# A change to a kernel

A Trainium2 kernel in raw Bass. Each change is traced through the code before it is run; then its result is given, and at the end why.

## The inputs

From the reference program:

~~~python
kernel_name = 'mk_hybrid_d1_jaxref_r4_a3fcd7'
~~~

The reference program's inputs, by name, type and shape:

~~~text
L0_attn_a_hidden_states: float32 [8, 512, 256]
L0_attn_a_Wq: float32 [256, 256]
L0_attn_a_bq: float32 [256]
L0_attn_a_Wk: float32 [256, 256]
L0_attn_a_bk: float32 [256]
L0_attn_a_Wv: float32 [256, 256]
L0_attn_a_bv: float32 [256]
L0_attn_a_Wo: float32 [256, 256]
L0_attn_a_bo: float32 [256]
L0_attn_b_conv_w: float32 [256, 1, 4]
L0_attn_b_conv_b: float32 [256]
L0_attn_b_x_proj_dt_w: float32 [64, 256]
L0_attn_b_dt_proj_w: float32 [256, 64]
L0_attn_b_dt_proj_b: float32 [256]
L0_attn_b_B_proj_w: float32 [16, 256]
L0_attn_b_C_proj_w: float32 [16, 256]
L0_attn_b_A_log: float32 [256, 16]
L0_attn_b_D_param: float32 [256]
L0_ffn_router_w: float32 [256, 8]
L0_ffn_w1: float32 [8, 256, 512]
L0_ffn_w3: float32 [8, 256, 512]
L0_ffn_w2: float32 [8, 512, 256]
~~~

## The kernel

This version passes the check below. Parts that the changes do not touch are left out, as marked.

~~~python
from contextlib import ExitStack
import concourse.bass as bass
from concourse import mybir
F32 = mybir.dt.float32
BF16 = mybir.dt.bfloat16
I32 = mybir.dt.int32
ALU = mybir.AluOpType
ACT = mybir.ActivationFunctionType
AX = mybir.AxisListType
P = 128
B, S, H = 8, 512, 256
NH, HD = 16, 16
T = B * S
NT = T // P
QT = S // P
HC = H // P
# ... lines 17 to 30 left out
RB = 8
NS, RANK, TAPS = 16, 64, 4
BCR = 2 * NS
# ... lines 34 to 46 left out
def rows(v, n):
    return v.rearrange("(a n) -> a n", a=1).to_broadcast([P, n])
def build_attention(nc, sems, x, cf, cb, d, eps, way, rest, x_rest):
# ... lines 50 to 56 left out
    with ExitStack() as ctx:
        def sb(name, shape, dt=F32):
            return ctx.enter_context(nc.sbuf_tensor(name, shape, dt))
        def ps(name, shape):
            return ctx.enter_context(nc.psum_tensor(name, shape, F32))
        used = []
        def sem(name):
            used.append(sems.enter_context(nc.semaphore(name)))
            return used[-1]
# ... lines 66 to 75 left out
        xT = sb("at_xT", [P, HC, S])
        qk32 = sb("qk32", [P, 4, S])
        parts = sb("parts", [P, SPLITS, 4, S], BF16)
        KS = [sb(f"KS{i}", [MROWS, NH, S], BF16) for i in range(2)]
        QS = [sb(f"QS{i}", [MROWS, NH, S], BF16) for i in range(2)]
        V = [sb(f"V{i}", [P, QT, NH, HG]) for i in range(2)]
        rowmax = sb("rowmax", [P, QT, NH])
        m32 = sb("m32", [NH, S])
        mparts = sb("mparts", [NH, SPLITS, S], BF16)
        probs = [sb(f"probs{i}", [P, PTW]) for i in range(2)]
        recip = sb("recip", [P, 2, QT, 4])
        oT = sb("oT", [P, S])
        attn = sb("attn", [P, QT, H])
        attnT = sb("attnT", [P, HC, S])
        scr = nc.dram_tensor("qk_parts", [2, SPLITS, 4, P, S], BF16).ap()
# ... lines 91 to 134 left out
        def schedule(eng, norm, project, values, maxima, attend):
            for b in range(2):
                norm(b)
                project(b, b)
                values(b, b)
            maxima(0, 0)
            attend(0, 0, True, True)
            with eng.Fori(0, (B - 4) // 2) as it:
                for par in range(2):
                    attend(2 * it + 1 + par, 1 - par, True, True)
            attend(B - 3, 1, True, True)
            attend(B - 2, 0, True, False)
            attend(B - 1, 1, False, False)
# ... lines 148 to 159 left out
        def _(sp):
# ... lines 161 to 167 left out
            def store_parts(b, par):
                split, read = b + 1, 16 * 12 * (b - 1)
                sp.compute_val(read)
                sp.wait_ge(qk_part3, split)
# ... lines 172 to 201 left out
            schedule(sp, norm, project, values, maxima, attend)
        @block.gpsimd
        def _(pool):
# ... lines 205 to 221 left out
            schedule(pool, norm, project, values, maxima, attend)
            way.scatter(pool, B - 1, (B - 1) % 2)
        @block.scalar
        def _(act):
# ... lines 226 to 230 left out
            def turned(b):
                for c in range(HC):
                    act.wait_ge(xT_psum, HC * b + c + 1)
                    nc.scalar.copy(xT[:, c, :], misc[1 - c][:, :]).then_inc(xT_ready, 1)
# ... lines 235 to 253 left out
            def second_part(b):
                act.wait_ge(m_rest1, b + 1)
                nc.scalar.copy(mparts[:, 1, :], m32[:, :]).then_inc(m_part2, 1)
# ... lines 257 to 259 left out
            def group_out(b, g):
# ... lines 261 to 263 left out
                nc.scalar.copy(oT[:, :], O[:, :]).then_inc(oT_evac, 1)
            def attend(b, par, nxt, more):
                for h in range(NH):
                    if h >= 2:
                        act.wait_ge(pv_done, NH * b + h - 1)
                    elif not isinstance(b, int) or b >= 1:
# ... lines 270 to 294 left out
                for c in range(HC):
                    act.wait_ge(aT_psum, HC * b + c + 1)
                    nc.scalar.copy(attnT[:, c, :], misc[1 - c][:, :]).then_inc(aT_evac, 1)
            nc.scalar.preload_act_table_set(LN_EXP)
            act.wait_ge(w_in, 16 * NW)
            schedule(act, norm, project, values, maxima, attend)
# ... lines 301 to 303 left out
        def _(dve):
# ... lines 305 to 315 left out
            def normalize(b):
# ... lines 317 to 319 left out
                for i in range(QT):
                    last = nc.vector.tensor_scalar(xh[:, i, :], x[:, QT * b + i, :], mv[:, i, 0:1], rstd[:, i:i + 1],
                                                   ALU.subtract, ALU.mult)
                last.then_inc(xh_ready, 1)
            def values(b, par):
                if not isinstance(b, int) or b >= 2:
                    dve.wait_ge(pv_done, NH * (b - 1))
                for n in range(2):
                    dve.wait_ge(v_psum, 2 * b + n + 1)
                    nc.vector.tensor_tensor(
                        V[par][:, 2 * n:2 * n + 2, :, 0:HD],
                        misc[1 - n][:, :].rearrange("p (i h e) -> p i h e", i=2, h=NH),
                        vbias[:, :].rearrange("p (a h e) -> p a h e", a=1, h=NH).to_broadcast([P, 2, NH, HD]),
                        ALU.add).then_inc(v_evac, 1)
# ... lines 334 to 338 left out
            def split(b, step):
# ... lines 340 to 342 left out
                elif step == 1:
# ... lines 344 to 351 left out
            def project(b, par):
                for step in range(3):
                    split(b, step)
# ... lines 355 to 357 left out
            def group(b, g):
# ... lines 359 to 365 left out
                nc.vector.tensor_tensor(a, o[:, :, :, 0:HD],
                                        recip[:, g % 2].rearrange("p i (h a) -> p i h a", a=1).to_broadcast([P, QT, 4, HD]),
                                        ALU.mult).then_inc(o_read, 1)
            def attend(b, par, nxt, more):
                for h in range(NH):
# ... lines 371 to 377 left out
                    if more and h in SPLIT_SLOTS:
                        split(b + 2, SPLIT_SLOTS.index(h))
# ... lines 380 to 391 left out
                for n in range(2):
# ... lines 393 to 395 left out
                    nc.vector.tensor_tensor(xb, xb, pair, ALU.add).then_inc(wo_evac, 1)
                    dve.wait_ge(wo_evac, 2 * b + n + 1)
                    nc.vector.tensor_tensor(
                        xb, xb, obias[:, :].rearrange("p (a e) -> p a e", a=1).to_broadcast([P, 2, H]),
                        ALU.add).then_inc(wo_sum, 1)
# ... lines 401 to 409 left out
            schedule(dve, norm, project, values, maxima, attend)
# ... lines 411 to 416 left out
        def _(pe):
# ... lines 418 to 479 left out
            def scores(b, par, h, ahead):
                for n, kts in enumerate(((0,), (1,), (2, 3))):
# ... lines 482 to 486 left out
                    for kt in kts:
                        w = S - kt * P
                        nc.tensor.matmul(sc[n][:, at:at + w], KS[par][:, h, kt * P:(kt + 1) * P], QS[par][:, h, kt * P:S],
# ... lines 490 to 493 left out
            def weigh(b, par, h, ahead):
# ... lines 495 to 498 left out
                for kt in range(QT):
                    if kt == 1:
                        ahead(1)
                    last = nc.tensor.matmul(O[r, kt * P:S], V[par][:, kt, h, :], probs[h % 2][:, KOFF[kt]:KOFF[kt] + S - kt * P],
                                            start=kt == 0, stop=kt == QT - 1, skip_group_check=True)
                last.then_inc(pv_done, 1)
            def turn_heads(b, g, more):
# ... lines 506 to 511 left out
                elif g >= 2:
# ... lines 513 to 518 left out
            def attend(b, par, nxt, more):
                pe.wait_ge(m_stacked, 16 * SPLITS * (b + 1))
                for h in range(NH):
# ... lines 522 to 539 left out
                    if not isinstance(b, int) or b >= 1:
# ... lines 541 to 548 left out
                        if h == 4:
                            way.count(pe, b - 1)
# ... lines 551 to 576 left out
            schedule(pe, norm, project, values, maxima, attend)
# ... lines 578 to 580 left out
            way.count(pe, B - 1)
    return used + way.used
class Router:
    CHOOSE, PLACE = 12, 9
    def __init__(self, nc, keep_sems, keep, tag, x, cf, eps, zero, xs, scattered):
        def sb(name, shape, dt=F32):
            return keep.enter_context(nc.sbuf_tensor(f"{tag}_{name}", shape, dt))
        self.tag, self.zero, self.scattered = tag, zero, scattered
        self.router = sb("router", [P, HC, E])
        self.slots = [sb(f"slots{c}", [P, NT], I32) for c in range(2)]
        self.weights = [sb(f"weights{c}", [P, NT]) for c in range(2)]
# ... lines 592 to 594 left out
        self.slotr = sb("slotr", [P, 2, NT])
        self.gap = sb("gap", [P, NT])
        self.router_in, self.step_end, self.pads_ready, self.gap_ready, self.ratio_ready = (
            keep_sems.enter_context(nc.semaphore(f"{tag}_{name}"))
# ... lines 599 to 607 left out
        self.tiles = cf[:, CF_TB:CF_TB + MTILES * E].rearrange("p (t e) -> p t e", e=E)
    def begin(self, sems, ctx, turn_banks, logit_bank, xT=None):
        nc = self.nc
        def sb(name, shape, dt=F32):
            return ctx.enter_context(nc.sbuf_tensor(f"{self.tag}_{name}", shape, dt))
        def sem(name):
            self.used.append(sems.enter_context(nc.semaphore(f"{self.tag}_{name}")))
            return self.used[-1]
# ... lines 616 to 623 left out
        self.xT = sb("xT", [P, HC, S]) if xT is None else xT
# ... lines 625 to 629 left out
        self.both = sb("both", [P, QT, E])
# ... lines 631 to 650 left out
    def end(self, ctx):
        nc = self.nc
        def sb(name, shape, dt=F32):
            return ctx.enter_context(nc.sbuf_tensor(f"{self.tag}_{name}", shape, dt))
        self.gap1 = sb("gap1", [P, NT])
# ... lines 656 to 662 left out
        self.cmp = sb("cmp", [P, 2, NT, E - 1])
        self.less = sb("less", [P, 2, NT])
# ... lines 665 to 678 left out
    def normalize(self, dve, r, par):
# ... lines 680 to 682 left out
        for i in range(QT):
            last = nc.vector.tensor_scalar(self.xh[par][:, i, :], self.x[:, QT * r + i, :], self.mv[:, i, 0:1],
                                           self.rstd[:, i:i + 1], ALU.subtract, ALU.mult)
# ... lines 686 to 689 left out
    def choose(self, dve, r):
# ... lines 691 to 696 left out
        def over_e(a):
            return a.rearrange("p (t a) -> p t a", a=1).to_broadcast([P, QT, E])
        dve.wait_ge(self.routed, r + 1)
        then(nc.vector.tensor_copy(self.lg[:, :, :], self.logit_bank[:, 0:QT * E].rearrange("p (t e) -> p t e", e=E)))
        for c in range(2):
            then(nc.vector.tensor_reduce(self.top[c][:, :], self.lg[:, :, :], AX.X, ALU.max))
            then(nc.vector.tensor_tensor(self.tmp[:, :, :], self.lg[:, :, :], over_e(self.top[c][:, :]), ALU.is_equal))
            then(nc.vector.tensor_tensor(self.tmp[:, :, :], self.tmp[:, :, :], self.iota, ALU.mult))
            then(nc.vector.tensor_reduce(self.pick[:, :], self.tmp[:, :, :], AX.X, ALU.min))
            then(nc.vector.tensor_tensor(self.hot[c][:, :, :], self.iota, over_e(self.pick[:, :]), ALU.is_equal))
            if c == 0:
                then(nc.vector.scalar_tensor_tensor(out=self.lg[:, :, :], in0=self.hot[0][:, :, :], scalar=-BIG,
                                                    in1=self.lg[:, :, :], op0=ALU.mult, op1=ALU.add))
        assert k == self.CHOOSE
        nc.vector.tensor_tensor(self.both[:, :, :], self.hot[0][:, :, :], self.hot[1][:, :, :], ALU.add).then_inc(self.both_ready, 1)
        nc.vector.tensor_tensor(self.gap[:, bass.ds(QT * r, QT)], self.top[1][:, :], self.top[0][:, :],
                                ALU.subtract).then_inc(self.gap_ready, 1)
    def place(self, dve, r, par):
# ... lines 715 to 723 left out
        then(nc.vector.tensor_tensor_scan(self.run[:, :, :].rearrange(flat), self.fresh, self.total[:, :, :].rearrange(flat), 0.0,
                                          ALU.mult, ALU.add))
        then(nc.vector.tensor_tensor(self.run[:, :, :], self.run[:, :, :],
                                     self.free[:, :].rearrange("p (e a) -> p e a", a=1).to_broadcast([P, E, QT]), ALU.add))
        then(nc.vector.tensor_copy(self.free[:, :], self.run[:, :, QT - 1]))
        then(nc.vector.tensor_tensor(self.run[:, :, :], self.run[:, :, :], self.total[:, :, :], ALU.subtract))
        ins = nc.vector.tensor_tensor(self.place_[:, :, :], self.logit_bank[:, 128:128 + QT * E].rearrange("p (t e) -> p t e", e=E),
                                      self.run[:, :, :].rearrange("p e t -> p t e"), ALU.add)
        ins.then_inc(self.placed, 1)
        dve.wait_ge(self.placed, r + 1)
        for c in range(2):
            then(nc.vector.tensor_tensor(self.tmp[:, :, :], self.hot[c][:, :, :], self.place_[:, :, :], ALU.mult))
            then(nc.vector.tensor_reduce(self.slotf[:, c, :], self.tmp[:, :, :], AX.X, ALU.add))
        assert k == self.CHOOSE + self.PLACE
        nc.vector.tensor_copy(self.slot_now[par][:, :, :], self.slotf[:, :, :]).then_inc(self.slot_ready, 1)
        for c in range(2):
            nc.vector.tensor_scalar(self.slotr[:, c, bass.ds(QT * r, QT)], self.slotf[:, c, :], 0.0, None, ALU.add)
    def finish_dve(self, dve):
        nc = self.nc
        done = 1
        def then(ins):
            nonlocal done
            done += 1
            ins.then_inc(self.step_end, 1)
            dve.wait_ge(self.step_end, done)
        then(nc.vector.tensor_tensor(self.padf[:, :], self.free[:, :], self.part.to_broadcast([P, E]), ALU.add))
        nc.vector.tensor_copy(self.pads[:, :], self.padf[:, :]).then_inc(self.pads_ready, 1)
        then(nc.vector.tensor_tensor(self.padded[:, :], self.free[:, :], self.region, ALU.subtract))
        then(nc.vector.tensor_scalar(self.padded[:, :], self.padded[:, :], 1.0 / P, (P - 1) / (2.0 * P), ALU.mult, ALU.add))
        then(nc.vector.tensor_scalar(self.padded[:, :], self.padded[:, :], MAGIC, MAGIC, ALU.add, ALU.subtract))
        then(nc.vector.tensor_scalar(self.padded[:, :], self.padded[:, :], float(P), None, ALU.mult))
        then(nc.vector.tensor_tensor_scan(self.ends[:, :], self.ones[:, 0:E], self.padded[:, :], 0.0, ALU.mult, ALU.add))
        then(nc.vector.tensor_tensor(self.tcmp[:, :, :], self.tiles,
                                     self.ends[:, :].rearrange("p (a e) -> p a e", a=1).to_broadcast([P, MTILES, E]), ALU.is_ge))
        then(nc.vector.tensor_reduce(self.tsum[:, :], self.tcmp[:, :, :], AX.X, ALU.add))
        then(nc.vector.tensor_scalar(self.tile_expert[:, :], self.tsum[:, :], float(E - 1), None, ALU.min))
        then(nc.vector.tensor_scalar(self.delta[:, :], self.padded[:, :], -1.0, float(CAP), ALU.mult, ALU.add))
        shape = [P, 2, NT, E - 1]
        then(nc.vector.tensor_tensor(self.cmp[:, :, :, :], self.slotr[:, :, :].rearrange("p c (t a) -> p c t a", a=1).to_broadcast(shape),
                                     self.region[:, 1:E].rearrange("p (a b e) -> p a b e", a=1, b=1).to_broadcast(shape), ALU.is_ge))
        then(nc.vector.tensor_tensor(self.cmp[:, :, :, :], self.cmp[:, :, :, :],
                                     self.delta[:, 0:E - 1].rearrange("p (a b e) -> p a b e", a=1, b=1).to_broadcast(shape), ALU.mult))
        then(nc.vector.tensor_reduce(self.less[:, :, :], self.cmp[:, :, :, :], AX.X, ALU.add))
        for c in range(2):
            then(nc.vector.tensor_tensor(self.slots[c][:, :], self.slotr[:, c, :], self.less[:, c, :], ALU.subtract))
        then(nc.vector.scalar_tensor_tensor(out=self.delta[:, E - 1:E], in0=self.ends[:, E - 1:E], scalar=-float(ROUTED),
                                            in1=self.delta[:, E - 1:E], op0=ALU.add, op1=ALU.add))
        then(nc.vector.tensor_tensor(self.tcmp[:, :, :], self.tcmp[:, :, :],
                                     self.delta[:, :].rearrange("p (a e) -> p a e", a=1).to_broadcast([P, MTILES, E]), ALU.mult))
        then(nc.vector.tensor_reduce(self.tsum[:, :], self.tcmp[:, :, :], AX.X, ALU.add))
        then(nc.vector.tensor_tensor(self.tile_row[:, :], self.tsum[:, :], self.tiles[:, :, 0], ALU.add))
        dve.wait_ge(self.ratio_ready, 1)
        then(nc.vector.tensor_scalar(self.gap1[:, :], self.gap[:, :], 1.0, None, ALU.add))
        then(nc.vector.reciprocal(self.weights[0][:, :], self.gap1[:, :]))
        then(nc.vector.tensor_tensor(self.weights[1][:, :], self.gap[:, :], self.weights[0][:, :], ALU.mult))
# ... lines 779 to 784 left out
    def turned_out(self, act, r):
        for c in range(HC):
            act.wait_ge(self.turned, HC * r + c + 1)
            self.nc.scalar.copy(self.xT[:, c, :], self.turn_banks[c][:, :]).then_inc(self.xT_ready, 1)
# ... lines 789 to 805 left out
    def count(self, pe, r):
        pe.wait_ge(self.both_ready, r + 1)
        b = self.both[:, :, :].rearrange("p t e -> p (t e)")
        self.nc.tensor.matmul(self.logit_bank[:, 128:128 + QT * E], self.earlier, b, start=True, stop=True)
        self.nc.tensor.matmul(self.logit_bank[:, 256:256 + QT * E], self.ones, b, start=True, stop=True).then_inc(self.counted, 1)
    def _tick(self, n):
        return self.nc.gpsimd.tensor_tensor(self.tick[:, n:n + 1], self.part, self.part, ALU.mult)
# ... lines 813 to 826 left out
    def finish_pool(self, pool):
# ... lines 828 to 831 left out
        pool.wait_ge(self.scattered, 16 * (2 * NT + E))
def build_experts(nc, sems, tag, cf, weights, weights_in, w_in, xs, ys, tile_expert, tile_row, stored):
    ident = cf[:, CF_ID:CF_ID + P]
    w1, w3, w2 = weights
    with ExitStack() as ctx:
        def sb(name, shape, dt=F32):
            return ctx.enter_context(nc.sbuf_tensor(f"{tag}_{name}", shape, dt))
        def ps(name, shape):
            return ctx.enter_context(nc.psum_tensor(f"{tag}_{name}", shape, F32))
        def sem(name):
            return sems.enter_context(nc.semaphore(f"{tag}_{name}"))
# ... lines 843 to 893 left out
        def _(act):
            nc.scalar.preload_act_table(ACT.Silu)
            def copy_x(t, par):
                act.wait_ge(x_turned, t + 1)
                nc.scalar.copy(xT[par][:, :, :], xT_p[:, 0:HC * P].rearrange("p (c t) -> p c t", c=HC)).then_inc(xT_ready, 1)
            def tile(t, par, more=True):
# ... lines 900 to 904 left out
                nc.scalar.copy(hT[par][:, :, :], hT_p[:, :, :]).then_inc(hT_ready, 1)
# ... lines 906 to 912 left out
        def _(dve):
# ... lines 914 to 916 left out
            def gated(t, par):
                dve.wait_ge(up_done, t + 1)
                dve.wait_ge(silu_done, t + 1)
                nc.vector.tensor_tensor(hid[par][:, :], gate[par][:, :], up_p[par][:, :], ALU.mult).then_inc(hid_ready, 1)
# ... lines 921 to 924 left out
            def round_(it):
                for n in range(LB):
# ... lines 927 to 930 left out
                    elif not isinstance(it, int):
# ... lines 932 to 997 left out
class Gather:
    def __init__(self, nc, sems, ctx, tag, x, ys, way, fetched):
        self.nc, self.x, self.ys, self.way, self.fetched = nc, x, ys, way, fetched
        self.got = ctx.enter_context(nc.sbuf_tensor(f"{tag}_got", [P, RB, 2, H], F32))
        self.first = sems.enter_context(nc.semaphore(f"{tag}_first"))
        self.added = sems.enter_context(nc.semaphore(f"{tag}_added"))
    def fetch(self, pool, tiles):
        for t in tiles:
            if t >= RB:
                pool.wait_ge(self.added, t - RB + 1)
            for c in range(2):
                pool.indirect_dma_start(out=self.got[:, t % RB, c, :], out_offset=None, in_=self.ys,
                                        in_offset=bass.IndirectOffsetOnAxis(ap=self.way.slots[c][:, t:t + 1], axis=0)
                                        ).then_inc(self.fetched[t % RB], 16)
        for n in range(RB):
            pool.wait_ge(self.fetched[n], 32 * (tiles[-1] + 1) // RB)
    def add(self, dve, tiles):
        for t in tiles:
            dve.wait_ge(self.fetched[t % RB], 32 * (t // RB + 1))
            self.nc.vector.scalar_tensor_tensor(out=self.x[:, t, :], in0=self.got[:, t % RB, 0, :],
                                                scalar=self.way.weights[0][:, t:t + 1], in1=self.x[:, t, :],
                                                op0=ALU.mult, op1=ALU.add).then_inc(self.first, 1)
        for t in tiles:
            dve.wait_ge(self.first, t + 1)
            self.nc.vector.scalar_tensor_tensor(out=self.x[:, t, :], in0=self.got[:, t % RB, 1, :],
                                                scalar=self.way.weights[1][:, t:t + 1], in1=self.x[:, t, :],
                                                op0=ALU.mult, op1=ALU.add).then_inc(self.added, 1)
def build_combine(nc, sems, tag, x, ys, way, fetched, out):
    with ExitStack() as ctx:
        gather = Gather(nc, sems, ctx, tag, x, ys, way, fetched)
# ... lines 1028 to 1030 left out
        def _(pool):
            gather.fetch(pool, range(NT))
        @block.vector
        def _(dve):
            for t in range(NT):
                gather.add(dve, [t])
        @block.sync
        def _(sp):
            for t in range(0, NT, 2):
                sp.wait_ge(gather.added, t + 2)
                sp.dma_start(out[:, t:t + 2, :], x[:, t:t + 2, :]).then_inc(written, 16)
            sp.wait_ge(written, 16 * (NT // 2))
# ... lines 1043 to 1048 stand in the diff
            return ctx.enter_context(nc.sbuf_tensor(f"ma_{name}", shape, dt))
        def ps(name, shape):
            return ctx.enter_context(nc.psum_tensor(f"ma_{name}", shape, F32))
        def sem(name):
            return sems.enter_context(nc.semaphore(f"ma_{name}"))
        convw = sb("convw", [P, HC, TAPS])
        convb = sb("convb", [P, HC])
        wdt = sb("wdt", [P, HC, RANK])
        wdt2 = sb("wdt2", [RANK, H])
        dtb = sb("dtb", [P, HC])
        wbc = sb("wbc", [P, HC, SPLITS * BCR])
        A = sb("A", [P, HC, NS])
# ... lines 1061 to 1068 left out
        xp = sb("xp", [P, HC, TAPS - 1 + S])
        xc = [sb(f"xc{i}", [P, HC, S]) for i in range(2)]
        low = sb("low", [RANK, S])
        mag = sb("mag", [P, HC, S])
        ez = sb("ez", [P, HC, S])
        up = sb("up", [P, HC, S])
        pos = sb("pos", [P, HC, S])
        dt = [sb(f"dt{i}", [P, HC, S]) for i in range(2)]
        dtx = [sb(f"dtx{i}", [P, HC, S]) for i in range(2)]
        bc32 = sb("bc32", [SPLITS * BCR, S])
        bcs = [sb(f"bcs{i}", [SPLITS * BCR, S], BF16) for i in range(2)]
        dA = [sb(f"dA{i}", [P, HC, S]) for i in range(AHEAD)]
        dBx = [sb(f"dBx{i}", [P, HC, S]) for i in range(2)]
# ... lines 1082 to 1087 stand in the diff
        pp = [ps(f"pp{i}", [P, 512]) for i in range(2)]
        w_in = sem("w_in")
        setup = sem("setup")
        a_exp = sem("a_exp")
        stat_done = sem("stat_done")
        var_ready = sem("var_ready")
        ln_done = sem("ln_done")
        rstd_ready = sem("rstd_ready")
        xh_ready = sem("xh_ready")
        turned = sem("turned")
        xp_ready = sem("xp_ready")
        conv_done = sem("conv_done")
# ... lines 1100 to 1104 left out
        bc_rest1 = sem("bc_rest1")
        bc_part2 = sem("bc_part2")
        bc_ready = sem("bc_ready")
        z_done = sem("z_done")
        z_read = sem("z_read")
        exp_z = sem("exp_z")
        one_z = sem("one_z")
        soft_step = sem("soft_step")
        log_z = sem("log_z")
        dt_ready = sem("dt_ready")
        dtx_ready = sem("dtx_ready")
        spread_B = sem("spread_B")
# ... lines 1117 to 1122 stand in the diff
        y_ready = sem("y_ready")
# ... lines 1124 to 1129 stand in the diff
            for b in range(2):
                for n in sorted(norm):
                    norm[n](b, b)
                if b == 0:
                    for n in sorted(prepare):
                        prepare[n](0, 0)
            start()
            states(0, 0, True, True)
            with eng.Fori(0, (B - 4) // 2) as it:
                for par in range(2):
                    states(2 * it + 1 + par, 1 - par, True, True)
            states(B - 3, 1, True, True)
            states(B - 2, 0, True, False)
            states(B - 1, 1, False, False)
        def between(n, b, par, nxt, more, norm, prepare):
            if nxt and n in prepare:
                prepare[n](b + 1, 1 - par)
# ... lines 1147 to 1152 left out
            sp.dma_start(convw[:, :, :], d["conv_w"].rearrange(by_half, p=P)).then_inc(w_in, 16)
            sp.dma_start(convb[:, :], d["conv_b"]).then_inc(w_in, 16)
            sp.dma_start(wdt[:, :, :], d["x_proj_dt_w"].rearrange(by_half, p=P)).then_inc(w_in, 16)
            sp.dma_start(wdt2[:, :], d["dt_proj_w"]).then_inc(w_in, 16)
            sp.dma_start(dtb[:, :], d["dt_proj_b"]).then_inc(w_in, 16)
            sp.dma_start(wbc[:, :, :], d["BC_proj_w"].rearrange(by_half, p=P)).then_inc(w_in, 16)
            sp.dma_start(A[:, :, :], d["A_log"].rearrange(by_half, p=P)).then_inc(w_in, 16)
            sp.dma_start(D[:, :], d["D_param"]).then_inc(w_in, 16)
        @block.gpsimd
        def _(pool):
            def soft(b, par):
# ... lines 1164 to 1170 stand in the diff
                pool.wait_ge(soft_step, 3 * b + 2)
                nc.gpsimd.tensor_tensor(mag[:, :, :], mag[:, :, :], ez[:, :, :], ALU.add).then_inc(soft_step, 1)
                pool.wait_ge(soft_step, 3 * b + 3)
                nc.gpsimd.tensor_tensor(dt[par][:, :, :], mag[:, :, :], pos[:, :, :], ALU.add).then_inc(dt_ready, 1)
                pool.wait_ge(dt_ready, b + 1)
                nc.gpsimd.tensor_tensor(dtx[par][:, :, :], dt[par][:, :, :], xc[par][:, :, :], ALU.mult).then_inc(dtx_ready, 1)
            def split(b, par):
                pool.wait_ge(bc_copied, b + 1)
                nc.gpsimd.tensor_tensor(bc32[:, :], bc32[:, :], bcs[par][:, :], ALU.subtract).then_inc(bc_rest1, 1)
                pool.wait_ge(bc_part2, b + 1)
# ... lines 1181 to 1189 stand in the diff
            way2.start_pool(pool)
            gather.fetch(pool, range(2 * QT))
            schedule(pool, {}, prepare, lambda: gather.fetch(pool, range(2 * QT, NT)), states)
            way2.scatter(pool, B - 1, (B - 1) % 2)
        @block.scalar
        def _(act):
            nc.scalar.preload_act_table_set(LN_EXP)
            act.wait_ge(w_in, 16 * NW)
            nc.scalar.activation(A[:, :, :], A[:, :, :], ACT.Exp).then_inc(a_exp, 1)
            def inv_std(b, par):
                act.wait_ge(var_ready, b + 1)
                nc.scalar.activation(lnvar[:, :], mv[:, :, 1], ACT.Ln, bias=eps[:, 0:1]).then_inc(ln_done, 1)
                act.wait_ge(ln_done, b + 1)
                nc.scalar.activation(rstd[:, :], lnvar[:, :], ACT.Exp, scale=-0.5).then_inc(rstd_ready, 1)
            def turn(b, par):
                for c in range(HC):
                    act.wait_ge(turned, HC * b + c + 1)
                    nc.scalar.copy(xp[:, c, TAPS - 1:], pp[c][:, :]).then_inc(xp_ready, 1)
# ... lines 1208 to 1215 left out
            def low_rank(b, par):
                act.wait_ge(low_done, b + 1)
                nc.scalar.copy(low[:, :], pp[0][0:RANK, :]).then_inc(low_ready, 1)
                act.wait_ge(bc_done, b + 1)
                if not isinstance(b, int) or b >= 2:
                    act.wait_ge(spread_C, NS * (b - 1))
                if not isinstance(b, int) or b >= 1:
                    act.wait_ge(bc_ready, b)
                nc.scalar.copy(bcs[par][:, :], pp[1][0:SPLITS * BCR, :])
                nc.scalar.copy(bc32[:, :], pp[1][0:SPLITS * BCR, :]).then_inc(bc_copied, 1)
            def second_part(b, par):
                act.wait_ge(bc_rest1, b + 1)
                nc.scalar.copy(bcs[par][BCR:2 * BCR], bc32[BCR:2 * BCR])
                nc.scalar.copy(bcs[par][2 * BCR:3 * BCR], bc32[2 * BCR:3 * BCR]).then_inc(bc_part2, 1)
# ... lines 1230 to 1239 left out
                nc.scalar.activation(up[:, :, :], ez[:, :, :], ACT.Identity, bias=1.0).then_inc(one_z, 1)
                act.wait_ge(one_z, b + 1)
                nc.scalar.activation(mag[:, :, :], up[:, :, :], ACT.Ln).then_inc(log_z, 1)
            norm = {14: inv_std}
            prepare = {4: turn, 7: conv, 9: low_rank, 10: second_part, 11: softplus}
            def states(b, par, nxt, more):
                act.wait_ge(dt_ready, b + 1)
                for n in range(NS):
                    g = NS * b + n
                    if n >= AHEAD or not isinstance(b, int) or b >= 1:
                        act.wait_ge(scanned, g - AHEAD + 1)
# ... lines 1251 to 1256 stand in the diff
                            way2.inv_std(act, b - 1)
                        if n == 13:
                            way2.turned_out(act, b - 1)
            act.wait_ge(setup, 1)
            schedule(act, norm, prepare, lambda: None, states)
            way2.inv_std(act, B - 1)
            way2.turned_out(act, B - 1)
        @block.vector
        def _(dve):
            nc.vector.memset(xp[:, :, 0:TAPS - 1], 0.0)
            for i in range(AHEAD):
                nc.vector.memset(dA[i][:, :, 0:1], 0.0)
            dve.wait_ge(w_in, 16 * NW)
            for c in range(HC):
                for k in range(TAPS):
                    nc.vector.tensor_scalar(taps[:, c, k, :], ident, convw[:, c, k:k + 1], None, ALU.mult)
# ... lines 1273 to 1278 stand in the diff
                    last = nc.vector.bn_stats(stats[:, i, :], x[:, QT * b + i, :])
                last.then_inc(stat_done, 1)
                dve.wait_ge(stat_done, b + 1)
                nc.vector.memset(pause[:, :], 0.0)
                for i in range(QT):
                    last = nc.vector.bn_aggr(mv[:, i, :], stats[:, i, :])
                last.then_inc(var_ready, 1)
            def normalize(b, par):
                dve.wait_ge(rstd_ready, b + 1)
                if not isinstance(b, int) or b >= 1:
                    dve.wait_ge(turned, HC * b)
                for i in range(QT):
                    last = nc.vector.tensor_scalar(xh[:, i, :], x[:, QT * b + i, :], mv[:, i, 0:1], rstd[:, i:i + 1],
# ... lines 1292 to 1300 stand in the diff
                dve.wait_ge(spread_B, g + 1)
# ... lines 1302 to 1315 stand in the diff
                nc.vector.tensor_tensor(hC[n % 2][:, :, :], hs[n % 2][:, :, :], both(bC[n % 2]), ALU.mult).then_inc(hC_ready, 1)
            def start():
                drive(0, 0, 0)
                scan(0, 0, 0)
            def states(b, par, nxt, more):
                for n in range(NS):
                    if n:
                        drive(b, par, n)
                        scan(b, par, n)
                    read(b, par, n)
                    between(n, b, par, nxt, more, norm, {})
                    if isinstance(b, int) and b == 0:
                        if n < 12:
                            gather.add(dve, range(2 * QT + 2 * n, 2 * QT + 2 * n + 2))
                        else:
                            dve.wait_ge(gather.added, NT)
                    else:
                        if n == 3:
                            dve.wait_ge(y_added, HC * b)
                            nc.vector.memset(pause[:, :], 0.0)
                            way2.stats(dve, b - 1)
                        if n == 6:
                            way2.normalize(dve, b - 1, 1 - par)
                        if n == 14:
                            way2.choose(dve, b - 1)
                        if n == 15:
                            way2.place(dve, b - 1, 1 - par)
                if nxt:
                    drive(b + 1, 1 - par, 0)
                dve.wait_ge(summed, NS * (b + 1))
                if not isinstance(b, int) or b >= 1:
                    dve.wait_ge(y_turned, HC * b)
                for c in range(HC):
                    last = nc.vector.scalar_tensor_tensor(out=yT[:, c, :], in0=xc[par][:, c, :], scalar=D[:, c:c + 1],
                                                          in1=yp[:, c, :], op0=ALU.mult, op1=ALU.add)
                last.then_inc(y_ready, 1)
                if nxt:
                    scan(b + 1, 1 - par, 0)
                for c in range(HC):
                    dve.wait_ge(y_turned, HC * b + c + 1)
# ... lines 1356 to 1363 stand in the diff
            way2.normalize(dve, B - 1, (B - 1) % 2)
            way2.choose(dve, B - 1)
            way2.place(dve, B - 1, (B - 1) % 2)
        @block.tensor
        def _(pe):
            def turn(b, par):
                pe.wait_ge(xh_ready, b + 1)
                if not isinstance(b, int) or b >= 2:
                    pe.wait_ge(y_added, HC * (b - 1))
                elif b == 1:
                    pe.wait_ge(z_read, HC)
                for c in range(HC):
# ... lines 1376 to 1378 left out
            def conv(c):
                def step(b, par):
                    pe.wait_ge(xp_ready, HC * (b + 1))
                    for k in range(TAPS):
                        last = nc.tensor.matmul(pp[c][:, :], taps[:, c, k, :], xp[:, c, k:k + S], start=k == 0, stop=k == TAPS - 1)
# ... lines 1384 to 1389 left out
                last.then_inc(low_done, 1)
                for c in range(HC):
                    last = nc.tensor.matmul(pp[1][0:SPLITS * BCR, :], wbc[:, c, :], xc[par][:, c, :], start=c == 0, stop=c == HC - 1)
                last.then_inc(bc_done, 1)
            def zed(b, par):
                pe.wait_ge(low_ready, b + 1)
                pe.wait_ge(bc_copied, b + 1)
                for c in range(HC):
                    nc.tensor.matmul(pp[c][:, :], wdt2[:, c * P:(c + 1) * P], low[:, :], start=True, stop=True).then_inc(z_done, 1)
            prepare = {1: turn, 4: conv(0), 5: conv(1), 7: low_rank, 9: zed}
            def spread(b, par, n):
                g = NS * b + n
# ... lines 1402 to 1417 stand in the diff
                    last = nc.tensor.matmul(yp[:, c, :], ident, hC[n % 2][:, c, :], start=n == 0, stop=n == NS - 1)
                last.then_inc(summed, 1)
            def states(b, par, nxt, more):
                for n in range(NS):
                    if n < NS - 1:
                        spread(b, par, n + 1)
                    elif nxt:
                        spread(b + 1, 1 - par, 0)
                    between(n, b, par, nxt, more, {}, prepare)
                    add_up(b, par, n)
                    if not isinstance(b, int) or b >= 1:
                        if n == 12:
# ... lines 1430 to 1436 left out
                        if n == 14:
                            way2.count(pe, b - 1)
# ... lines 1439 to 1450 left out
            schedule(pe, {}, prepare, lambda: spread(0, 0, 0), states)
# ... lines 1452 to 1454 left out
            way2.count(pe, B - 1)
def build_ffn(nc, sems, tag, cf, weights_in, xs, ys, way, stored):
    with ExitStack() as ctx:
        def sb(name, shape):
            return ctx.enter_context(nc.sbuf_tensor(f"{tag}_{name}", shape, F32))
# ... lines 1460 to 1476 left out
def build_layers(nc, hidden, cf_in, cb_in, attention_in, mamba_in, ffn_in, out):
# ... lines 1478 to 1481 left out
    ys = nc.dram_tensor("expert_rows_out", [MTILES * P, H], F32).ap()
    with ExitStack() as sems, ExitStack() as ctx:
        x = ctx.enter_context(nc.sbuf_tensor("x", [P, NT, H], F32))
# ... lines 1485 to 1492 left out
        pool_dmas = [(sems.enter_context(nc.semaphore(f"scattered_{tag}")),
                      [sems.enter_context(nc.semaphore(f"stored_{tag}_{i}")) for i in range(LB)],
                      [sems.enter_context(nc.semaphore(f"fetched_{tag}_{i}")) for i in range(RB)]) for tag in ("f1", "f2")]
        with nc.Block() as block:
            @block.sync
            def _(sp):
# ... lines 1499 to 1502 left out
                sp.dma_start(xs[E * CAP:ROWS].rearrange(token_major, p=P),
                             zero[:, :, :].to_broadcast([P, SPARE, H])).then_inc(cleared, 16)
# ... lines 1505 to 1552 left out
def kernel(**inputs):
# ... lines 1554 to 1585 left out
    out = nc.dram_tensor("out_0_dram", (B, S, H), _mybir.dt.from_np(_np.dtype("float32")), kind="ExternalOutput").ap()
# ... lines 1587 to 1589 left out
~~~

## The check

Each version is built for the chip and then run in the instruction-level simulator with its race detector on. The run must end, and the outputs must be finite and agree with the reference within bounds. A version can fail by a data race, a semaphore race, a deadlock, NaN or inf, wrong values, a read of memory that it has not written, or a refusal by the build. The simulator fills memory that was never written with NaN and refuses most reads of bytes that still belong to an earlier tile. The race detector takes semaphore waits and drains, with what follows from them, as order. Queue order serves between TensorE's matmuls and transposes, except in the row-tile case below; on another engine it does not order a compute instruction's write after an earlier compute instruction's read, whatever the distance. It also counts as data races, when nothing orders them, two engines on one PSUM bank and 32-partition quadrant, reads included; two matmuls from different row tiles of one tiling mode into one bank and quadrant; and two Pool instructions in which different Q7 cores both read or both write the same 16 partitions, the cores being counted from each operand's start partition. A wait on an engine's compute instruction covers its earlier compute instructions. Most reads of SBUF or PSUM bytes last written under another tensor's name are refused, padding included.

## Change 1, to the kernel above

~~~diff
--- before.py
+++ after.py
@@ -1043,6 +1043,8 @@
 def build_mamba(nc, sems, x, cf, cb, d, eps, ys, way1, fetched, way2):
     ident = cf[:, CF_ID:CF_ID + P]
     AHEAD = 4
+    POOL_DRIVES = (4, 6, 8, 10)
+    POOL_READS = (3, 5, 7, 9)
     ones = cf[:, CF_ONE:CF_ONE + 1].rearrange("p (a t) -> p a t", a=1).to_broadcast([P, HC, S])
     with ExitStack() as ctx:
         def sb(name, shape, dt=F32):
@@ -1082,6 +1084,8 @@
         hs = [sb(f"hs{i}", [P, HC, S]) for i in range(2)]
         hC = [sb(f"hC{i}", [P, HC, S]) for i in range(2)]
         yT = sb("yT", [P, HC, S])
+        sB = [sb(f"sB{i}", [P, S]) for i in range(2)]
+        sC = [sb(f"sC{i}", [P, S]) for i in range(2)]
         bB = [ps(f"bB{i}", [P, 512]) for i in range(2)]
         bC = [ps(f"bC{i}", [P, 512]) for i in range(2)]
         yp = ps("yp", [P, HC, 512])
@@ -1117,6 +1121,10 @@
         spread_C = sem("spread_C")
         dA_ready = sem("dA_ready")
         dBx_ready = sem("dBx_ready")
+        dBx_pool = sem("dBx_pool")
+        hC_pool = sem("hC_pool")
+        B_copied = sem("B_copied")
+        C_copied = sem("C_copied")
         scanned = sem("scanned")
         hC_ready = sem("hC_ready")
         summed = sem("summed")
@@ -1124,6 +1132,28 @@
         y_turned = sem("y_turned")
         y_added = sem("y_added")
         NW = 8
+        def both(bank):
+            return bank[:, :].rearrange("p (a t) -> p a t", a=1).to_broadcast([P, HC, S])
+        def count(b, n, states):
+            return len(states) * b + sum(k <= n for k in states)
+        def others(states):
+            return [n for n in range(NS) if n not in states]
+        def driven(b, n):
+            if n < 0:
+                return driven(b - 1, n + NS)
+            if n in POOL_DRIVES:
+                return dBx_pool, count(b, n, POOL_DRIVES)
+            return dBx_ready, count(b, n, others(POOL_DRIVES))
+        def was_read(b, n):
+            if n < 0:
+                return was_read(b - 1, n + NS)
+            if n in POOL_READS:
+                return hC_pool, count(b, n, POOL_READS)
+            return hC_ready, count(b, n, others(POOL_READS))
+        def bank_read(n, b, states, copied, done):
+            if n < 0:
+                return bank_read(n + NS, b - 1, states, copied, done)
+            return (copied, count(b, n, states)) if n in states else done(b, n)
         gather = Gather(nc, sems, ctx, "f1", x, ys, way1, fetched)
         way2.begin(sems, ctx, pp, pp[0])
         def schedule(eng, norm, prepare, start, states):
@@ -1164,7 +1194,8 @@
                 pool.wait_ge(log_z, b + 1)
                 if not isinstance(b, int) or b >= 2:
                     pool.wait_ge(dA_ready, NS * (b - 1))
-                    pool.wait_ge(dBx_ready, NS * (b - 1))
+                    pool.wait_ge(*driven(b - 2, NS - 1))
+                    pool.wait_ge(*driven(b - 2, POOL_DRIVES[-1]))
                 nc.gpsimd.tensor_tensor(up[:, :, :], up[:, :, :], ones, ALU.subtract).then_inc(soft_step, 1)
                 pool.wait_ge(soft_step, 3 * b + 1)
                 nc.gpsimd.tensor_tensor(ez[:, :, :], ez[:, :, :], up[:, :, :], ALU.subtract).then_inc(soft_step, 1)
@@ -1181,9 +1212,22 @@
                 r = slice(2 * BCR, 3 * BCR)
                 nc.gpsimd.tensor_tensor(bcs[par][r], bc32[r], bcs[par][r], ALU.subtract).then_inc(bc_ready, 1)
                 pool.wait_ge(bc_ready, b + 1)
-            prepare = {0: split, 1: soft}
+            prepare = {7: split, 11: soft}
             def states(b, par, nxt, more):
-                for n in range(2):
+                for n in range(NS):
+                    if n + 1 in POOL_DRIVES:
+                        m = n + 1
+                        pool.wait_ge(scanned, NS * b + m - 1)
+                        pool.wait_ge(B_copied, count(b, m, POOL_DRIVES))
+                        nc.gpsimd.tensor_tensor(dBx[m % 2][:, :, :], dtx[par][:, :, :], both(sB[POOL_DRIVES.index(m) % 2]),
+                                                ALU.mult).then_inc(dBx_pool, 1)
+                    if n in POOL_READS:
+                        pool.wait_ge(scanned, NS * b + n + 1)
+                        pool.wait_ge(C_copied, count(b, n, POOL_READS))
+                        pool.wait_ge(summed, NS * b + n - 1)
+                        nc.gpsimd.tensor_tensor(hC[n % 2][:, :, :], hs[n % 2][:, :, :], both(sC[POOL_READS.index(n) % 2]),
+                                                ALU.mult).then_inc(hC_pool, 1)
+                        pool.wait_ge(*was_read(b, n))
                     between(n, b, par, nxt, more, {}, prepare)
                 if not isinstance(b, int) or b >= 1:
                     way2.scatter(pool, b - 1, 1 - par)
@@ -1251,6 +1295,18 @@
                     for c in range(HC):
                         last = nc.scalar.activation(dA[n % AHEAD][:, c, 1:], dt[par][:, c, 1:], ACT.Exp, scale=A[:, c, n:n + 1])
                     last.then_inc(dA_ready, 1)
+                    if n in POOL_DRIVES:
+                        k = POOL_DRIVES.index(n)
+                        act.wait_ge(spread_B, g + 1)
+                        if k >= 2 or not isinstance(b, int) or b >= 1:
+                            act.wait_ge(dBx_pool, count(b, n, POOL_DRIVES) - 2)
+                        nc.scalar.copy(sB[k % 2][:, :], bB[n % 2][:, :]).then_inc(B_copied, 1)
+                    if n in POOL_READS:
+                        k = POOL_READS.index(n)
+                        act.wait_ge(spread_C, g + 1)
+                        if k >= 2 or not isinstance(b, int) or b >= 1:
+                            act.wait_ge(hC_pool, count(b, n, POOL_READS) - 2)
+                        nc.scalar.copy(sC[k % 2][:, :], bC[n % 2][:, :]).then_inc(C_copied, 1)
                     between(n, b, par, nxt, more, norm, prepare)
                     if not isinstance(b, int) or b >= 1:
                         if n == 5:
@@ -1273,6 +1329,9 @@
             dve.wait_ge(a_exp, 1)
             nc.vector.tensor_scalar(A[:, :, :], A[:, :, :], -1.0, None, ALU.mult).then_inc(setup, 1)
             def norm_stats(b, par):
+                if isinstance(b, int) and b < 2:
+                    gather.add(dve, range(QT * b, QT * b + QT))
+                    dve.wait_ge(gather.added, QT * b + QT)
                 if isinstance(b, int) and b == 2:
                     dve.wait_ge(gather.added, NT - 2)
                 for i in range(QT):
@@ -1292,9 +1351,9 @@
                                                    ALU.subtract, ALU.mult)
                 last.then_inc(xh_ready, 1)
             norm = {11: norm_stats, 15: normalize}
-            def both(bank):
-                return bank[:, :].rearrange("p (a t) -> p a t", a=1).to_broadcast([P, HC, S])
             def drive(b, par, n):
+                if n in POOL_DRIVES:
+                    return
                 g = NS * b + n
                 if n == 0:
                     dve.wait_ge(dtx_ready, b + 1)
@@ -1302,14 +1361,18 @@
                 nc.vector.tensor_tensor(dBx[n % 2][:, :, :], dtx[par][:, :, :], both(bB[n % 2]), ALU.mult).then_inc(dBx_ready, 1)
             def scan(b, par, n):
                 g = NS * b + n
-                dve.wait_ge(dBx_ready, g + 1)
+                dve.wait_ge(*driven(b, n))
                 dve.wait_ge(dA_ready, g + 1)
+                if n - 2 in POOL_READS:
+                    dve.wait_ge(*was_read(b, n - 2))
                 flat = "p c t -> p (c t)"
                 nc.vector.tensor_tensor_scan(hs[n % 2][:, :, :].rearrange(flat), dA[n % AHEAD][:, :, :].rearrange(flat),
                                              dBx[n % 2][:, :, :].rearrange(flat), 0.0, ALU.mult, ALU.add).then_inc(scanned, 1)
             def read(b, par, n):
                 g = NS * b + n
                 dve.wait_ge(scanned, g + 1)
+                if n in POOL_READS:
+                    return
                 dve.wait_ge(spread_C, g + 1)
                 if n >= 2 or not isinstance(b, int) or b >= 1:
                     dve.wait_ge(summed, g - 1)
@@ -1356,8 +1419,6 @@
                     xb = x[:, bass.ds(QT * b, QT), c * P:(c + 1) * P]
                     nc.vector.tensor_tensor(xb, xb, pp[c][:, :].rearrange("p (i e) -> p i e", i=QT), ALU.add).then_inc(y_added, 1)
             way2.start_dve(dve)
-            gather.add(dve, range(2 * QT))
-            dve.wait_ge(gather.added, 2 * QT)
             schedule(dve, norm, {}, start, states)
             dve.wait_ge(y_added, HC * B)
             way2.stats(dve, B - 1)
@@ -1402,16 +1463,15 @@
                 if n == 0:
                     pe.wait_ge(bc_ready, b + 1)
                 if n >= 2 or not isinstance(b, int) or b >= 1:
-                    pe.wait_ge(dBx_ready, g - 1)
+                    pe.wait_ge(*bank_read(n - 2, b, POOL_DRIVES, B_copied, driven))
                 sel = cb[0:SPLITS * BCR, CB_SEL + n * P:CB_SEL + (n + 1) * P]
                 nc.tensor.matmul(bB[n % 2][:, :], sel, bcs[par][:, :], start=True, stop=True).then_inc(spread_B, 1)
                 if n >= 2 or not isinstance(b, int) or b >= 1:
-                    pe.wait_ge(hC_ready, g - 1)
+                    pe.wait_ge(*bank_read(n - 2, b, POOL_READS, C_copied, was_read))
                 sel = cb[0:SPLITS * BCR, CB_SEL + (NS + n) * P:CB_SEL + (NS + n + 1) * P]
                 nc.tensor.matmul(bC[n % 2][:, :], sel, bcs[par][:, :], start=True, stop=True).then_inc(spread_C, 1)
             def add_up(b, par, n):
-                g = NS * b + n
-                pe.wait_ge(hC_ready, g + 1)
+                pe.wait_ge(*was_read(b, n))
                 if n == 0 and (not isinstance(b, int) or b >= 1):
                     pe.wait_ge(y_ready, b)
                 for c in range(HC):
~~~

### Trace

1. The hunks, in order.
   - POOL_DRIVES = (4, 6, 8, 10) and POOL_READS = (3, 5, 7, 9) are added.
   - Four fp32 [P, 512] SBUF tiles are added, sB0/1 and sC0/1: 8 KiB per partition.
   - Four semaphores are added: dBx_pool, hC_pool, B_copied, C_copied.
   - `both` moves up, and the helpers count, others, driven, was_read and bank_read are added.
   - Pool `soft`: the dBx_ready wait becomes two `driven` waits.
   - Pool `prepare` goes from {0, 1} to {7, 11}, and its states loop now covers 16 slots with drives into dBx and reads into hC.
   - ACT copies bB to sB and bC to sC for the Pool states.
   - DVE norm_stats for b = 0, 1 now holds the gather adds of tiles 0..7.
   - DVE drive and read skip the Pool states, and scan waits on driven and was_read.
   - The eight adds before schedule are removed.
   - PE waits use bank_read and was_read.

2. Operand legality. Pool reads dtx, sB, hs and sC and writes dBx and hC, all SBUF. The PSUM banks bB and bC are read by ACT only for those states, which suits the rule in the Trainium skill's PSUM page that GpSimd cannot touch PSUM. The space total cannot be formed from the printed lines; growth is 8 KiB.

3. Do the counts line up? Take b = 0, m = 4. Pool waits `scanned` >= 3, so scan 2, the last reader of dBx[0], is finished. `B_copied` >= count(0, 4) = 1 is met by ACT's first copy. Scan 4 waits `driven(0, 4)` = (dBx_pool, 1). For b = 1, k = 0, ACT waits dBx_pool >= 5 - 2 = 3, which is drive 8 of batch 0, the last reader of sB[0]. DVE counts for others: state 15 gives 12b + 12. These agree.

4. Is hC safe? For n = 3 Pool writes hC[1] after `summed` >= 2, which is add_up(1), the last reader of hC[1]. Scan 5 overwrites hs[1] and waits `was_read(b, 3)`. hC_pool counts 4b + k + 1. Closed by the `if n - 2 in POOL_READS` wait.

5. PE banks: spread(4) writes bB[0] after bank_read(2), which is dBx_ready >= 3 (DVE states 0, 1, 2). spread(6) waits B_copied >= 1, ACT's copy of state 4. spread_C(5) waits C_copied >= 1. One reader per bank and state is waited for, so no bank conflict shows here.

6. `soft` in a middle trip, target b = 3: driven(1, 15) = dBx_ready 24 and driven(1, 10) = dBx_pool 8 cover all sixteen drives that read dtx[1] in batch 1. dA_ready 32 covers dt[1].

7. Can Pool at slot 7 block on split(b + 1) for ever? It needs bc_copied from ACT slot 9 and bc_part2 from ACT slot 10. ACT at n = 10 needs scan 6, spread_B of state 10, and dBx_pool >= 4b + 2. PE issues spread(10) after add_up(8), which needs read 8, scan 8 and Pool drive 8. Pool issues drive 8 at n = 7, ahead of split. ACT at n = 9 needs spread_C of state 9, which follows add_up(7), and Pool read 7 also precedes split. So in a steady batch the chain goes forward.

8. Batch 0 is different, as Pool also carries the gather. The unchanged line is `schedule(pool, {}, prepare, lambda: gather.fetch(pool, range(2 * QT, NT)), states)`. schedule calls `start()` and then `states(0, 0, True, True)`, so Pool issues the whole fetch of tiles 8..31 before its first drive or read. Do the fetch's waits depend on DVE progress inside batch 0?

9. In fetch, `if t >= RB: pool.wait_ge(self.added, t - RB + 1)` with RB = 8. Tile 8 needs added >= 1, tile 16 needs 9, tile 23 needs 16, tile 24 needs 17, tile 31 needs 24. Here NT = 4096 / 128 = 32 and QT = 4.

10. DVE's supply of `added`: norm_stats(0) adds tiles 0..3 and norm_stats(1) adds 4..7, giving 8. In states(0), each n < 12 adds tiles 8 + 2n and 9 + 2n, after read and between.
    - n = 0: tiles 8, 9, added 10.
    - n = 1: added 12.
    - n = 2: added 14.
    - n = 3: `read` waits scanned >= 4 and returns, as 3 is in POOL_READS; tiles 14, 15 follow, added 16.
    - n = 4: `drive` returns at once; `scan(0, 0, 4)` waits driven(0, 4) = dBx_pool >= 1.

11. dBx_pool is incremented only by the Pool instruction in `states`, first at n = 3 of batch 0. Pool at that time is inside fetch. With added at 16 it passes tile 23 and stops at tile 24, wanting added >= 17. The 17th add is DVE's n = 4 work, behind the scan that wants dBx_pool >= 1. Each waits for the other.

12. Could anything else raise either semaphore? `added` is incremented only in `Gather.add`, called on DVE in order; the later norm slots 11 and 15 come after n = 4. dBx_pool has the one producer. Each engine executes its waits in its own stream, so Pool cannot reach states past the fetch. Before the change DVE drove every state itself, so it could run through n = 11 while Pool fetched. The cycle is therefore new.

13. Do the other engines escape? PE stops at add_up(3), which wants hC_pool >= 1, a Pool read behind the same fetch. ACT goes on until its scanned waits. Nothing frees the pair.

14. Is there an earlier failure? The moved adds in norm_stats keep tile order 0..7, so `first` and `added` still count as t + 1. They end with `dve.wait_ge(gather.added, QT * b + QT)` before bn_stats reads x. Initial split(0) and soft(0) on Pool run in the same order as before. sB and sC are written by ACT before any reader. No race or stale read shows before the stop.

15. Weighing: the cycle between Pool's tile-24 wait on added >= 17 and DVE's scan-4 wait on dBx_pool >= 1 holds on every schedule, in batch 0. The steady-state counting is sound but is not reached. The run is expected to hang.

Verdict before the run: it deadlocks (chance of passing: 3 in 100).

### Result

The version deadlocked.

~~~text
DeadlockException: Deadlock detected!
simulate(): machine quiescent with 46 timeline(s) still parked — deadlock:
  core 0 I-10908: parked on SemWait { wait: SyncWait { sync_type: semaphore, id: 238, ant_name: Some("ma_dBx_pool"), wait_mode: sem_ge_imm, wait_value: Some(1), wait_reg: None }, receive_overhead_ns: 11 }
  core 0 I-12745: parked on SemWait { wait: SyncWait { sync_type: semaphore, id: 239, ant_name: Some("ma_hC_pool"), wait_mode: sem_ge_imm, wait_value: Some(1), wait_reg: None }, receive_overhead_ns: 29 }
[cut]
~~~

## Trying a fix

Steps 8 to 13 found this fault. `ma_dBx_pool` wait value 1 is DVE's scan 4 and `ma_hC_pool` wait value 1 is PE's `add_up` of state 3. The cut message does not print Pool's `added` wait. Tiles 24 to 31 must be fetched from within Pool's states.

~~~diff
--- before.py
+++ after.py
@@ -1229,4 +1229,6 @@
                                                 ALU.mult).then_inc(hC_pool, 1)
                         pool.wait_ge(*was_read(b, n))
+                    if isinstance(b, int) and b == 0 and n == 7:
+                        gather.fetch(pool, range(6 * QT, NT))
                     between(n, b, par, nxt, more, {}, prepare)
                 if not isinstance(b, int) or b >= 1:
@@ -1234,5 +1236,5 @@
             way2.start_pool(pool)
             gather.fetch(pool, range(2 * QT))
-            schedule(pool, {}, prepare, lambda: gather.fetch(pool, range(2 * QT, NT)), states)
+            schedule(pool, {}, prepare, lambda: gather.fetch(pool, range(2 * QT, 6 * QT)), states)
             way2.scatter(pool, B - 1, (B - 1) % 2)
         @block.scalar
~~~

Tiles 8 to 23 need `added` of at most 16, met by DVE's slot 3 without Pool. Tiles 24 to 31 need at most 24, met at slot 7 after drive 6 and read 5; DVE first wants tile 24 at slot 8. Both calls end on a multiple of `RB`, so the closing waits of 96 and 128 are reachable. The remaining risk is a fault in later slots or in left-out waits, since the first run stopped before them. Chance of passing: 83 in 100.

The patched version passed the check.

The run confirms that a split of the fetch at tile 24 removes the cycle, and that later slots and batches pass; the patched version was not run on a chip. The patch cures the fault. Pool's first drive still follows the `fetched` waits for 96, and `split(b + 1)` in batch 0 follows those for 128. Fetching the last tiles from within Pool's states is one way to break the cycle; the "must" above is too strict, as Pool states that all come after slot 7 of batch 0 would break it too (not run). The two hunks were run only together.

## Why change 1 failed

The rule comes from the code: each engine executes its waits in program order, so an increment that stands behind a blocked wait in the same stream cannot release it. Before the change DVE drove and read every state itself, so its adds through slot 7, which bring `added` to the 24 that the fetch needs, did not depend on Pool passing that fetch. A chip would hang too (not run), as the Trainium skill's page on hangs lists unsatisfiable semaphore waits as a cause.

The trace in hindsight. Steps 8 to 11 decided it, and their numbers recount. Step 13 is false in "ACT goes on until its scanned waits". At n = 5 ACT's scanned wait is for 2 and is met; it then waits `spread_C` >= 6, and PE issues spread(5) only after add_up(3). Step 12 is false in that DVE could run through n = 11 while Pool fetched: ACT's `second_part` at slot 10 waits for `bc_rest1` of Pool's split(1), behind the fetch, and ACT makes dA of state 11 only after it. The fetch needs DVE only through n = 7, so the conclusion that the cycle is new stands. Of steps 3 to 7, the first run reached little more than ACT's first copies into sC and sB and PE's spread(4). The patched version ran the later states and batches and passed.

To carry over. When work moves to another engine's queue, list everything that queue issues ahead of it, such as a prologue hook, and check whether those waits need progress that now depends on the moved work.
